# A change to a kernel

A Trainium2 kernel in raw Bass. Each change is traced through the code before it is run; then its result is given, and at the end why.

## The inputs

From the reference program:

~~~python
kernel_name = 'mk_pixart_resid_d4_seqx_r8_13fe7b'
~~~

The reference program's inputs, by name, type and shape:

~~~text
x: float32 [2, 512, 128]
ctx_1024: float32 [2, 77, 128]
condB_tau: float32 [2]
fside_BxS2_0: float32 [2, 77]
condB_pt: float32 [2]
_lenS2: int32 [2]
L0_xcond_Wq: float32 [128, 128]
L0_xcond_bq: float32 [128]
L0_xcond_Wk: float32 [128, 128]
L0_xcond_bk: float32 [128]
L0_xcond_Wv: float32 [128, 128]
L0_xcond_bv: float32 [128]
L0_xcond_Wo: float32 [128, 128]
L0_xcond_bo: float32 [128]
L0_ffn_Wr: float32 [128, 8]
L0_ffn_W1: float32 [8, 128, 512]
L0_ffn_b1: float32 [8, 512]
L0_ffn_W2: float32 [8, 512, 128]
L0_ffn_b2: float32 [8, 128]
L1_xcond_Wq: float32 [128, 128]
L1_xcond_bq: float32 [128]
L1_xcond_Wk: float32 [128, 128]
L1_xcond_bk: float32 [128]
L1_xcond_Wv: float32 [128, 128]
L1_xcond_bv: float32 [128]
L1_xcond_Wo: float32 [128, 128]
L1_xcond_bo: float32 [128]
L1_ffn_router_w: float32 [16, 128]
L1_ffn_gate_up_proj: float32 [16, 128, 256]
L1_ffn_down_proj: float32 [16, 128, 128]
L1_ffn_shared_gate_w: float32 [512, 128]
L1_ffn_shared_up_w: float32 [512, 128]
L1_ffn_shared_down_w: float32 [128, 512]
L2_xcond_W_a: float32 [128, 128]
L2_xcond_W_c: float32 [128, 256]
L2_ffn_sg: float32 [352, 128]
L2_ffn_su: float32 [352, 128]
L2_ffn_sd: float32 [128, 352]
L2_ffn_rg: float32 [7, 352, 128]
L2_ffn_ru: float32 [7, 352, 128]
L2_ffn_rd: float32 [7, 128, 352]
L2_ffn_wr: float32 [7, 128]
L2_ffn_rb: float32 [7]
L3_xcond_Wq: float32 [128, 128]
L3_xcond_bq: float32 [128]
L3_xcond_Wk: float32 [128, 128]
L3_xcond_bk: float32 [128]
L3_xcond_Wv: float32 [128, 128]
L3_xcond_bv: float32 [128]
L3_xcond_Wo: float32 [128, 128]
L3_xcond_bo: float32 [128]
L3_ffn_wqkv: float32 [2, 128, 1536]
L3_ffn_q_scale: float32 [2, 64]
L3_ffn_k_scale: float32 [2, 64]
L3_ffn_wo: float32 [2, 512, 128]
L3_ffn_ln_g: float32 [2, 128]
L3_ffn_ln_b: float32 [2, 128]
L3_ffn_w1: float32 [2, 128, 682]
L3_ffn_b1: float32 [2, 682]
L3_ffn_w2: float32 [2, 341, 128]
L3_ffn_b2: float32 [2, 128]
~~~

## The kernel

This version passes the check below. Parts that the changes do not touch are left out, as marked.

~~~python
from contextlib import ExitStack
import numpy as np
import concourse.bass as bass
from concourse import mybir
F32 = mybir.dt.float32
F32R = mybir.dt.float32r
BF16 = mybir.dt.bfloat16
U32 = mybir.dt.uint32
I32 = mybir.dt.int32
ACT = mybir.ActivationFunctionType
ALU = mybir.AluOpType
AX = mybir.AxisListType
P = 128
B = 2
S = 512
T = B * S
NT = T // P
HT = NT // B
L = 77
EPS = 1e-5
H = 16
DK = P // H
G = 4
HG = H // G
GW = HG * L
NC = -(-H * L // P)
VW = H * (DK + 1)
VG = B * NC // 4
RING = 3
WMAX = 1088
UB = 4
LH = 8
LD = 64
INNER = LH * LD
WIN = 64
QK_SCALE = 8.0
DEPTH = 2
CH3 = 3
L3W = 3 * INNER + 4 * P + 2 * CH3 * P + CH3 * P
C_ID = 0
C_KM = C_ID + P
C_DM = C_KM + HG
C_VM = C_DM + 2
C_IO = C_VM + B * NC * H
C_SH = C_IO + L + 1
C_SE = C_SH + P
C_MS = C_SE + P
NCONST = C_MS + P + WIN
V_BQ = 0
V_BK = V_BQ + 3 * G
V_BV = V_BK + 3 * G
V_B1 = V_BV + 3
V_B2 = V_B1 + 32
V_LG = V_B2 + 8
V_LB = V_LG + DEPTH
# ... lines 56 to 58 left out
V_TAU = V_B23 + DEPTH
V_DEL = V_TAU + B * L
V_PT = V_DEL + B * L
V_RB = V_PT + B
V_QS = V_RB + 8
NVEC = V_QS + DEPTH * 4 * LD
NROW = 3 * P
MOE = ("gelu", "top1", "top2")
def moe_plan():
    plans = []
    first = 0
    for kind, experts, chunks in (("gelu", 8, 4), ("top1", 4 + 16, 1), ("top2", 8, 3)):
        units = [(e, b, c) for e in range(experts) for b in range(B) for c in range(chunks)]
        plans.append(dict(kind=kind, experts=experts, chunks=chunks, first=first, units=units))
        first += experts
    return plans, first
class Count:
    def __init__(self, engine, semaphore):
        self.engine, self.semaphore, self.value = engine, semaphore, 0
    def done(self, instruction):
        self.value += 1
        instruction.then_inc(self.semaphore, 1)
    def wait(self):
        self.engine.wait_ge(self.semaphore, self.value)
def build(nc, d, out, stages):
    plans, n_ring = moe_plan()
    ctx = ExitStack()
    with ctx:
        def sb(name, shape, dt=F32, where=None):
            return (where or ctx).enter_context(nc.sbuf_tensor(name, shape, dt))
        def sem(name):
            return ctx.enter_context(nc.semaphore(name))
        ps = ctx.enter_context(nc.psum_tensor("ps", [P, 8, S], F32))
# ... lines 92 to 102 left out
        rstd = sb("rstd", [P, NT])
        mhalf = sb("mhalf", [P, 16])
        gate = sb("gate", [P, 3, S])
        prod = sb("prod", [P, 3, S])
# ... lines 107 to 189 left out
        kT = sb("kT", [P, 4, T], F32, late)
        qT = sb("qT", [P, 2, LH, P], F32, late)
        v_all = sb("v_all", [P, NT, INNER], F32, late)
        sq = sb("sq", [P, 2, INNER], F32, late)
        r1 = sb("r1", [P, 2, INNER], F32, late)
        r2 = sb("r2", [P, 2, INNER], F32, late)
        qk = sb("qk", [P, 2, 2, INNER], F32, late)
        ssq = sb("ssq", [P, 2, 2 * LH], F32, late)
        rn = sb("rn", [P, 2, 2 * LH], F32, late)
        rq = sb("rq", [P, 2, 2, LH], F32, late)
        mx3 = sb("mx3", [P, 2, LH], F32, late)
        nb3 = sb("nb3", [P, 2, LH], F32, late)
        sum3 = sb("sum3", [P, 2, LH], F32, late)
        rs3 = sb("rs3", [P, 2, LH], F32, late)
        p3 = sb("p3", [P, 2, 2, 2 * P], F32, late)
        pT3 = sb("pT3", [P, 2, 4, P], F32, late)
# ... lines 206 to 209 left out
        s = {n: sem(n) for n in (
# ... lines 211 to 222 left out
            "out_ps", "y_taken", "acc_added", "yT_ps",
            "w3hi_ready", "w3lo_ready", "rope_ready", "q3_ps", "k3_ps", "v3_ps", "sq_ready", "v3_ready", "rot_ready", "kr_ready",
            "ssq_ready", "qk_ready", "qkT_ps", "qkT_ready", "sim_ps", "nb_ready", "p3_ready",
            "pT3_ps", "pT3_even", "pT3_odd", "pv3_ps", "on3_ready", "o3_ps", "ohi_ready", "olo_ready", "o3_out", "x3_added",
            "shift_ps", "hF_ready", "kept", "kept_added",
        )}
        s_w = [s["ld_w0"], s["ld_w1"], s["ld_w2"]]
        ATT_HEAD = (0, 2, 6)
        MOE_HEAD = (1, 3, 5)
# ... lines 232 to 235 left out
        WIDTH = (1024, 384, 1088)
        before = {st: 2 * n for n, st in enumerate(order)}
# ... lines 238 to 246 left out
        LAG = {"gelu": 2, "top1": 3, "top2": 2, "geglu": 2}
        def half(t, b):
            return t[:, b * S:(b + 1) * S]
        def tiles(b):
            return range(HT * b, HT * (b + 1))
        def first_of_group(kind, e, c):
            return c == 0 and (kind != "top1" or e in (0, 4))
        def last_of_group(kind, chunks, e, c):
            return c == chunks - 1 and (kind != "top1" or e in (3, 19))
        def group_of(kind, e, b):
            if kind == "top1":
                return (0 if e < 4 else 2) + b
            return 2 * e + b
        def rows_of(kind, c):
            return 96 if kind == "top2" and c == 2 else P
        def hid_cols(kind, c, up):
            if kind == "gelu":
                return c * P
            if kind == "top1":
                return up * P
            return up * 352 + c * P
        def out_cols(kind, c):
            return {"gelu": 512, "top1": 256, "top2": 704}[kind] + c * P
# ... lines 270 to 306 left out
        def _(pe):
            def three(dst, a_h, a_l, b_h, b_l, start=True, stop=True):
                pe.matmul(dst, a_h, b_h, start=start, stop=False)
                pe.matmul(dst, a_l, b_h, start=False, stop=False)
                return pe.matmul(dst, a_h, b_l, start=False, stop=stop)
            def head(ln, jx):
                for b in range(B):
                    pe.wait_ge(s["xn_ready"], 2 * ln + b + 1)
                    for k, t in enumerate(tiles(b)):
                        last = pe.transpose(bank[6 + b][:, k * P:(k + 1) * P], xn[:, t, :], ident)
                    last.then_inc(s["xT_ps"], 1)
# ... lines 318 to 355 left out
                def scores(t):
                    pe.wait_ge(s["q_lo"], 8 * i + (8 if t >= HT or t == 0 else 4))
                    if t == 0:
                        pe.wait_ge(s["k_ready"], i + 1)
                        pe.wait_ge(s["pool_set"], 3 + i)
                    else:
                        pe.wait_ge(s["sub_done"], NT * i + t)
                    for g in range(G):
                        last = pe.matmul(bank[g][:, 0:GW], qs[:, g, t * P:(t + 1) * P], k_st[:, t // HT, g, :],
                                         start=True, stop=True)
                    last.then_inc(s["score_ps"], 1)
                def turn(t):
                    pe.wait_ge(s["exp_done"], NT * i + t + 1)
                    for k in range(3):
                        n = 3 * (NT * i + t) + k
                        if 3 * t + k >= 2:
                            pe.wait_ge(s["pt_ready"], n - 1)
                        for c in range(4 * k, min(4 * k + 4, NC)):
                            last = pe.transpose(bank[4 + n % 2][:, (c % 4) * P:(c % 4 + 1) * P],
                                                e_sb[:, t % 2, c * P:(c + 1) * P], ident)
                        last.then_inc(s["pt_ps"], 1)
                def values(t):
                    pe.wait_ge(s["pt_ready"], 3 * (NT * i + t) + 3)
                    if t == 0:
                        pe.wait_ge(s["v_ready"], VG * (i + 1))
                    if t > 0:
                        pe.wait_ge(s["on_ready"], NT * i + t)
                    for c in range(NC):
                        last = pe.matmul(bank[7][:, 0:VW], pT[:, t % 2, c * P:(c + 1) * P],
                                         v_bd[:, (t // HT) * NC + c, :, :].rearrange("p h d -> p (h d)"),
                                         start=(c == 0), stop=(c == NC - 1))
                    last.then_inc(s["pv_ps"], 1)
                def turn_out(b):
                    pe.wait_ge(s["on_ready"], NT * i + HT * b + HT)
                    if b == 1:
                        pe.wait_ge(s["x_added"], before[("att", i)] + 1)
                    for k, t in enumerate(tiles(b)):
                        last = pe.transpose(bank[6][:, k * P:(k + 1) * P], on[:, t, :], ident)
                    last.then_inc(s["oT_ps"], 1)
                def project(b):
                    pe.wait_ge(s["oT_lo_ready"], 2 * i + b + 1)
                    pe.wait_ge(s["brow_ready"], i + 1)
                    for k in range(HT):
                        c = slice(k * P, (k + 1) * P)
                        pe.matmul(bank[6][:, c], ones[:, :], brow[:, :], start=True, stop=False)
                        last = three(bank[6][:, c], oT_hi[:, c], oT_lo[:, c], wo_hi[:, :], wo_lo[:, :], start=False)
                    last.then_inc(s["ao_ps"], 1)
# ... lines 403 to 470 left out
                def hid_w(e, c, up):
                    slot, c0 = (p["first"] + e) % RING, hid_cols(kind, c, up)
                    w = slice(c0, c0 + rows_of(kind, c))
                    return w_hi[:, slot, w], w_lo[:, slot, w]
                def out_w(e, c, r):
                    slot, c0 = (p["first"] + e) % RING, out_cols(kind, c)
                    return w_hi[0:r, slot, c0:c0 + P], w_lo[0:r, slot, c0:c0 + P]
# ... lines 478 to 518 left out
            def local(layer):
# ... lines 520 to 543 left out
                def turn_qk(t, what):
                    if what == 0:
                        pe.wait_ge(s["qk_ready"], n0 + t + 1)
                    if 2 * t + what > 0:
                        pe.wait_ge(s["qkT_ready"], 2 * (n0 + t) + what)
                    for c in range(4):
                        last = pe.transpose(bank[5][:, c * P:(c + 1) * P], qk[:, t % 2, what, c * P:(c + 1) * P], ident)
                    last.then_inc(s["qkT_ps"], 1)
                def sim(q):
                    t, pair = divmod(q, 4)
                    w = P + (WIN if t % HT else 0)
                    g = 4 * n0 + q
                    if pair == 0:
                        pe.wait_ge(s["qkT_ready"], 2 * (n0 + t) + 2)
                    if q >= 2:
                        pe.wait_ge(s["p3_ready"], g - 1)
                    for hh in range(2):
                        dst = bank[q % 2][:, hh * 192:hh * 192 + w]
                        pe.matmul(dst, ident_b[:, :], mask[:, P + WIN - w:P + WIN], start=True, stop=False)
                        last = pe.matmul(dst, qT[:, t % 2, 2 * pair + hh, :], kT[:, pair, (t + 1) * P - w:(t + 1) * P],
                                         start=False, stop=True)
                    last.then_inc(s["sim_ps"], 1)
                def turn_p(q):
                    t, pair = divmod(q, 4)
                    g = 4 * n0 + q
                    pe.wait_ge(s["p3_ready"], g + 1)
                    if q >= 2:
                        pe.wait_ge(s["pT3_odd" if q % 2 else "pT3_even"], g // 2)
                    for hh in range(2):
                        for blk in range(0 if t % HT else 1, 2):
                            k = 2 * hh + blk
                            last = pe.transpose(bank[2 + q % 2][:, k * P:(k + 1) * P],
                                                p3[:, q % 2, hh, blk * P:(blk + 1) * P], ident)
                    last.then_inc(s["pT3_ps"], 1)
                def pv(q):
                    t, pair = divmod(q, 4)
                    g = 4 * n0 + q
                    pe.wait_ge(s["pT3_odd" if q % 2 else "pT3_even"], g // 2 + 1)
                    pe.wait_ge(s["v3_ready"], n0 + t + 1)
                    if pair == 0 and t > 0:
                        pe.wait_ge(s["on3_ready"], n0 + t)
                    for hh in range(2):
                        h = 2 * pair + hh
                        blks = range(0 if t % HT else 1, 2)
                        for blk in blks:
# ... lines 589 to 600 left out
                for q in range(4 * NT):
                    t, pair = divmod(q, 4)
                    if pair < 2 and t + 1 < NT:
                        turn_qk(t + 1, pair)
                    if pair < 3 and t + 2 < NT:
                        proj(t + 2, pair)
                    turn_p(q)
                    if q + 2 < 4 * NT:
# ... lines 609 to 614 left out
                def out3(t):
                    pe.wait_ge(s["olo_ready"], n0 + t + 1)
                    if t >= 4:
                        pe.wait_ge(s["x3_added"], n0 + t - 3)
                    for c in range(4):
                        w = slice(3 * INNER + c * P, 3 * INNER + (c + 1) * P)
                        cc = slice(c * P, (c + 1) * P)
                        last = three(bank[4 + t % 4][:, 0:P], o_hi[:, t % 2, cc], o_lo[:, t % 2, cc],
                                     w3_hi[:, w], w3_lo[:, w], start=(c == 0), stop=(c == 3))
                    last.then_inc(s["o3_out"], 1)
# ... lines 625 to 640 left out
                def hid_w(e, c, up):
                    w0 = 4 * INNER + ((1 - up) * CH3 + c) * P
                    return w3_hi[:, w0:w0 + P], w3_lo[:, w0:w0 + P]
                def out_w(e, c, r):
                    w0 = 4 * INNER + (2 * CH3 + c) * P
                    return w3_hi[:, w0:w0 + P], w3_lo[:, w0:w0 + P]
# ... lines 647 to 655 left out
        def _(act):
            step = Count(act, s["act_step"])
            def split_w(n):
                m = 0 if n < 8 else 1 if n < 28 else 2
                act.wait_ge(s_w[n % RING], 16 * (n // RING + 1))
                if n >= RING:
                    act.wait_ge(s["out_ps"], units_through[n - RING])
                act.activation(w_hi[:, n % RING, 0:WIDTH[m]], w_raw[:, n % RING, 0:WIDTH[m]], ACT.Copy)\
                    .then_inc(s["whi_ready"], 1)
            def head(jx):
                for b in range(B):
                    act.wait_ge(s["xT_ps"], 2 * jx + b + 1)
                    act.activation(half(x_hi, b), bank[6 + b], ACT.Copy).then_inc(s["xhi_ready"], 1)
# ... lines 669 to 677 left out
                def out_hi(b):
                    act.wait_ge(s["oT_ps"], 2 * i + b + 1)
                    if b == 1:
                        act.wait_ge(s["ao_ps"], 2 * i + 1)
                    act.activation(oT_hi[:, :], bank[6], ACT.Copy).then_inc(s["oT_hi_ready"], 1)
# ... lines 683 to 740 left out
            def routed(m):
                head(MOE_HEAD[m])
                act.wait_ge(s["rt_sub"], m + 1)
                if m == 1:
                    act.activation(sm[:, 0, :], m8[:, :, 0], ACT.Exp, scale=-1.0).then_inc(s["rt_exp"], 1)
                else:
                    ne = 8 if m == 0 else 7
                    act.activation(lg[:, :, 0:ne], lg[:, :, 0:ne], ACT.Exp).then_inc(s["rt_exp"], 1)
                feed_forward(plans[m]["kind"], m, plans[m]["units"])
# ... lines 750 to 763 left out
            def split_w3(layer, part):
                w = (slice(0, 3 * INNER), slice(3 * INNER, L3W))[part]
                act.wait_ge(s["ld_w3"], 32 * (layer + 1))
                if layer == 1 and part == 1:
                    act.wait_ge(s["out_ps"], unit_base[4])
                act.activation(w3_hi[:, w], w3_raw[:, w], ACT.Copy).then_inc(s["w3hi_ready"], 1)
            def local(layer):
# ... lines 771 to 782 left out
                def square(t, what):
                    act.wait_ge(s[("q3_ps", "k3_ps")[what]], n0 + t + 1)
                    if t > 0 and what == 0:
                        act.wait_ge(s["ssq_ready"], n0 + t)
                    act.activation(sq[:, what, :], bank[6 + what], ACT.Square).then_inc(s["sq_ready"], 1)
                def take_v(t):
                    act.wait_ge(s["v3_ps"], n0 + t + 1)
                    act.activation(v_all[:, t, :], bank[6], ACT.Copy).then_inc(s["v3_ready"], 1)
                def take_qk(t, what):
                    act.wait_ge(s["qkT_ps"], 2 * (n0 + t) + what + 1)
                    src = bank[5].rearrange("p (c n) -> p c n", c=4)
                    if what:
                        act.activation(kT[:, :, t * P:(t + 1) * P], src, ACT.Copy).then_inc(s["qkT_ready"], 1)
                        return
                    if t == 0:
                        act.wait_ge(s["pool_set"], 6)
                    act.activation(qT[0:LD, t % 2, 0:LH:2, :], src[0:LD], ACT.Copy)
                    act.activation(qT[LD:P, t % 2, 1:LH:2, :], src[LD:P], ACT.Copy).then_inc(s["qkT_ready"], 1)
                def exps(q):
                    t, pair = divmod(q, 4)
                    w = P + (WIN if t % HT else 0)
                    g = 4 * n0 + q
# ... lines 805 to 807 left out
                    for hh in range(2):
                        h = 2 * pair + hh
                        last = act.activation(p3[:, q % 2, hh, 2 * P - w:2 * P], bank[q % 2][:, hh * 192:hh * 192 + w],
                                              ACT.Exp, bias=nb3[:, t % 2, h:h + 1], scale=rq[:, t % 2, 0, h:h + 1],
                                              accum_out=sum3[:, t % 2, h:h + 1])
                    last.then_inc(s["p3_ready"], 1)
                def take_p(q):
                    t = q // 4
                    act.wait_ge(s["pT3_ps"], 4 * n0 + q + 1)
                    if q >= 2:
                        act.wait_ge(s["pv3_ps"], 4 * n0 + q - 1)
                    blk = slice(0 if t % HT else 1, 2)
                    src = bank[3].rearrange("p (h k n) -> p h k n", h=2, k=2)[:, :, blk, :]
                    act.activation(pT3[:, 1, :, :].rearrange("p (h k) n -> p h k n", h=2)[:, :, blk, :], src, ACT.Copy)\
                        .then_inc(s["pT3_odd"], 1)
# ... lines 823 to 826 left out
                take_qk(0, 0)
                take_qk(0, 1)
                for q in range(4 * NT):
                    t, pair = divmod(q, 4)
                    exps(q)
                    if q and q % 2 == 0:
                        take_p(q - 1)
                    if pair < 2 and t + 1 < NT:
                        take_qk(t + 1, pair)
                    if pair < 2 and t + 2 < NT:
                        square(t + 2, pair)
                    if pair == 2 and t + 2 < NT:
                        take_v(t + 2)
                take_p(4 * NT - 1)
                if layer == 0 and ("loc", 1) in order:
                    split_w3(1, 0)
                for t in range(NT):
                    act.wait_ge(s["o3_ps"], n0 + t + 1)
                    if t >= 2:
                        act.wait_ge(s["o3_out"], n0 + t - 1)
                    act.activation(o_hi[:, t % 2, :], bank[t % 4], ACT.Copy).then_inc(s["ohi_ready"], 1)
                for b in range(B):
                    act.wait_ge(s["xT_ps"], 2 * jf + b + 1)
                    act.activation(ytmp[:, b, :], bank[6 + b], ACT.Identity, bias=vec[:, V_LB + layer:V_LB + layer + 1],
                                   scale=vec[:, V_LG + layer:V_LG + layer + 1]).then_inc(s["hF_ready"], 1)
                    act.wait_ge(s["hF_ready"], 2 * layer + b + 1)
                    act.activation(half(x_hi, b), ytmp[:, b, :], ACT.Copy).then_inc(s["xhi_ready"], 1)
                feed_forward("geglu", m, [(0, b, c) for b in range(B) for c in range(CH3)])
            if n_ring:
                split_w(0)
            for what, i in order:
                {"att": attention, "moe": routed, "l2x": lambda i: l2_attention(), "loc": local}[what](i)
                if (what, i) == ("att", 0):
                    act.wait_ge(s["gauss_d2"], 1)
                    act.activation(gauss[:, :, :], gauss[:, :, :], ACT.Exp, scale=-1.0 / 128.0)\
                        .then_inc(s["gauss_ready"], 1)
        @block.gpsimd
        def _(pool):
            step = Count(pool, s["pool_step"])
            def split_w(n):
                m = 0 if n < 8 else 1 if n < 28 else 2
                pool.wait_ge(s["whi_ready"], n + 1)
                w = slice(0, WIDTH[m])
                pool.tensor_tensor(w_lo[:, n % RING, w], w_raw[:, n % RING, w], w_hi[:, n % RING, w].bitcast(F32),
                                   ALU.subtract).then_inc(s["wlo_ready"], 1)
            def norm(ln):
                for b in range(B):
                    pool.wait_ge(s["ve_ready"], 2 * ln + b + 1)
                    pool.tensor_tensor(rstd[:, HT * b:HT * b + HT], ve[:, HT * b:HT * b + HT], mhalf[:, 0:HT], ALU.pow)\
                        .then_inc(s["rstd_ready"], 1)
            def attention(i):
                if i > 0:
                    pool.wait_ge(s["x_added"], before[("att", i)])
                step.done(pool.memset(e_sb[:, :, H * L:NC * P], 0.0))
                step.wait()
                pool.memset(qs[96:P, :, :].bitcast(F32), 1.0).then_inc(s["pool_set"], 1)
                pool.wait_ge(s["pool_set"], 3 + i)
                norm(ATT_HEAD[i])
            def routed(m):
                p = plans[m]
                kind, gb, cb = p["kind"], group_base[m], cb_base[m]
                norm(MOE_HEAD[m])
                skip = {"gelu": 0, "top1": 4, "top2": 1}[kind]
                def weights_of(e):
                    w = e - skip
                    if w == 0:
                        pool.wait_ge(s["ld_row"], 64 * (m + 1))
                    if w >= 2:
                        if kind == "top1":
                            pool.wait_ge(s["scaled"], 2 * (w - 1))
                        else:
                            pool.wait_ge(s["y_taken"], gb + 2 * (e - 1))
                    pool.wait_ge(s["wlo_ready"], min(p["first"] + max(e - 1, 0) + 2, n_ring))
                    if kind != "top1" and e >= 3:
                        pool.wait_ge(s["acc_added"], 14 * (m // 2) + 2 * (e - 2))
                    pool.partition_broadcast(cB[:, w % 2, :], crow[32 * (w % 4):32 * (w % 4) + 1, w // 4, :], P)\
                        .then_inc(s["cb_ready"], 1)
                    pool.wait_ge(s["cb_ready"], cb + w + 1)
                def add(e, b):
                    pool.wait_ge(s["y_taken"], gb + 2 * e + b + 1)
                    pool.tensor_tensor(half(acc, b), half(acc, b), ytmp[:, b, :], ALU.add).then_inc(s["acc_added"], 1)
                for e in range(p["experts"]):
                    if p["first"] + e + 1 < n_ring:
                        split_w(p["first"] + e + 1)
                    if e == 0 and skip == 0:
                        weights_of(0)
                    if kind != "top1" and e - 1 >= 1:
                        add(e - 1, 0)
                        add(e - 1, 1)
                    if e + 1 >= skip and e + 1 < p["experts"]:
                        weights_of(e + 1)
                if kind != "top1":
                    add(p["experts"] - 1, 0)
                    add(p["experts"] - 1, 1)
            def split_w3(layer, part):
                w = (slice(0, 3 * INNER), slice(3 * INNER, L3W))[part]
                pool.wait_ge(s["w3hi_ready"], 2 * layer + part + 1)
                pool.tensor_tensor(w3_lo[:, w], w3_raw[:, w], w3_hi[:, w].bitcast(F32), ALU.subtract)\
                    .then_inc(s["w3lo_ready"], 1)
            def local(layer):
                n0 = NT * layer
                if layer == 0:
                    pool.wait_ge(s["x_added"], before[("loc", 0)])
                    norm(7)
                    step.done(pool.memset(p3[:, :, :, 0:WIN], 0.0))
                    step.wait()
                    pool.memset(qT[:, :, :, :], 0.0).then_inc(s["pool_set"], 1)
                    split_w3(0, 0)
                for t in range(NT):
                    n = n0 + t
                    pool.wait_ge(s["kr_ready"], n + 1)
                    if t >= 2:
                        pool.wait_ge(s["qkT_ps"], 2 * n - 2)
                    pool.tensor_tensor(qk[:, t % 2, :, :], r1[:, :, :], r2[:, :, :], ALU.add)
                    pool.wait_ge(s["ssq_ready"], n + 1)
                    step.done(pool.tensor_tensor(rn[:, t % 2, :], ssq[:, t % 2, :], mhalf[:, 0:2 * LH], ALU.pow))
                    step.wait()
                    k = qk[:, t % 2, 1, :].rearrange("p (h d) -> p h d", h=LH)
                    pool.tensor_tensor(k, k, rn[:, t % 2, LH:2 * LH].unsqueeze(2).to_broadcast([P, LH, LD]), ALU.mult)\
                        .then_inc(s["qk_ready"], 1)
                    if t == 1:
                        split_w3(layer, 1)
                if layer == 0 and ("loc", 1) in order:
                    split_w3(1, 0)
                norm(8 + layer)
                if layer == 1:
                    pool.wait_ge(s["xn_ready"], 2 * 9 + 2)
                    pool.wait_ge(s["kept"], 1)
                    pool.tensor_tensor(x[:, :, :], x[:, :, :], kept[:, :, :], ALU.add).then_inc(s["kept_added"], 1)
            pool.memset(mhalf[:, :], -0.5).then_inc(s["pool_set"], 1)
            pool.memset(ones[:, :], 1.0).then_inc(s["pool_set"], 1)
            if n_ring:
                split_w(0)
            for what, i in order:
                {"att": attention, "moe": routed, "l2x": lambda i: norm(L2_HEAD), "loc": local}[what](i)
        @block.vector
        def _(dve):
            step = Count(dve, s["dve_step"])
            def then(instruction):
                step.done(instruction)
                step.wait()
            def split_low(dst, full, upper):
                return dve.tensor_tensor(dst, full, upper.bitcast(F32), ALU.subtract)
            def statistics(b):
                for t in tiles(b):
                    last = dve.bn_stats(stats[:, t, 0:6], x[:, t, :])
                then(last)
            def head(ln, jx, shifted=False):
                for b in range(B):
                    ts = slice(HT * b, HT * b + HT)
                    if shifted:
                        dve.wait_ge(s["shift_ps"], 2 * (ln - 8) + b + 1)
                        for k, t in enumerate(tiles(b)):
                            dve.bn_stats(stats[:, t, 0:6], x[:, t, 0:64])
                            last = dve.bn_stats(stats[:, t, 6:12], bank[b][:, 64 * k:64 * k + 64])
                        then(last)
                    else:
                        statistics(b)
                    for t in tiles(b):
                        last = dve.bn_aggr(mv[:, t, :], stats[:, t, 0:12 if shifted else 6])
                    then(last)
                    dve.tensor_scalar(ve[:, ts], mv[:, ts, 1], EPS, None, ALU.add).then_inc(s["ve_ready"], 1)
                for b in range(B):
                    dve.wait_ge(s["rstd_ready"], 2 * ln + b + 1)
                    for k, t in enumerate(tiles(b)):
                        if shifted:
                            dve.tensor_scalar(xn[:, t, 0:64], x[:, t, 0:64], mv[:, t, 0:1], rstd[:, t:t + 1],
                                              ALU.subtract, ALU.mult)
                            last = dve.tensor_scalar(xn[:, t, 64:P], bank[b][:, 64 * k:64 * k + 64], mv[:, t, 0:1],
                                                     rstd[:, t:t + 1], ALU.subtract, ALU.mult)
                        else:
                            last = dve.tensor_scalar(xn[:, t, :], x[:, t, :], mv[:, t, 0:1], rstd[:, t:t + 1],
                                                     ALU.subtract, ALU.mult)
                    last.then_inc(s["xn_ready"], 1)
                for b in range(B):
                    dve.wait_ge(s["xhi_ready"], 2 * jx + b + 1)
                    full = ytmp[:, b, :] if shifted else bank[6 + b]
                    split_low(half(x_lo, b), full, half(x_hi, b)).then_inc(s["xlo_ready"], 1)
            def x_tiles(b):
                return x[:, HT * b:HT * b + HT, :].rearrange("p t d -> p (t d)")
            def attention(i):
                w = aw[:, i, :]
                dve.wait_ge(s["ld_aw" if i == 0 else "ld_aw_more"], 16)
                dve.tensor_copy(wq_hi[:, :], w[:, 0:384])
                then(dve.tensor_copy(wo_hi[:, :], w[:, 896:1024]))
                split_low(wq_lo[:, :], w[:, 0:384], wq_hi[:, :])
                split_low(wo_lo[:, :], w[:, 896:1024], wo_hi[:, :]).then_inc(s["wsplit"], 1)
                dve.wait_ge(s["k_ps"], i + 1)
                for g in range(G):
                    last = dve.scalar_tensor_tensor(
                        out=k_f[:, g, :], in0=bank[4 + g // 3][0:96, (g % 3) * B * L:(g % 3 + 1) * B * L],
                        scalar=vec[0:96, V_BK + G * i + g:V_BK + G * i + g + 1], in1=tau_s[0:96, :],
                        op0=ALU.add, op1=ALU.mult)
                then(last)
                then(dve.tensor_copy(k_x[:, :, :], k_f[:, :, :]))
                then(split_low(k_x[32:64, :, :], k_f[32:64, :, :], k_x[32:64, :, :]))
                for g in range(G):
                    src = k_x[:, g, :].bitcast(F32).rearrange("p (b k) -> p b k", b=B)
                    last = dve.tensor_tensor(
                        k_st[0:96, :, g, :].rearrange("p b (j k) -> p b j k", j=HG),
                        src.unsqueeze(2).to_broadcast([96, B, HG, L]),
                        cst[0:96, C_KM:C_KM + HG].unsqueeze(1).unsqueeze(3).to_broadcast([96, B, HG, L]), ALU.mult)
                last.then_inc(s["k_ready"], 1)
                for vg in range(VG):
                    dve.wait_ge(s["v_ps"], VG * i + vg + 1)
                    src = bank[(6, 7, 4, 5, 6)[vg]].rearrange("p (c h d) -> p c h d", c=4, h=H)
                    m = cst[:, C_VM + 4 * vg * H:C_VM + 4 * (vg + 1) * H].rearrange("p (c h) -> p c h", c=4)
                    for q in range(4):
                        last = dve.tensor_tensor(v_bd[:, 4 * vg + q, :, 0:DK], src[:, q, :, :],
                                                 m[:, q, :].unsqueeze(2).to_broadcast([P, H, DK]), ALU.mult)
                    last.then_inc(s["v_ready"], 1)
                dve.wait_ge(s["brow_ps"], i + 1)
                dve.tensor_tensor(brow[:, :], bank[7][0:1, 0:P], rows[0:1, i * P:(i + 1) * P], ALU.add)\
                    .then_inc(s["brow_ready"], 1)
                head(ATT_HEAD[i], ATT_HEAD[i])
                for n in range(2 * G):
                    b, g = divmod(n, G)
                    dve.wait_ge(s["q_hi"], 8 * i + n + 1)
                    q = half(qs[64:96, g, :], b)
                    dve.scalar_tensor_tensor(out=q, in0=bank[g][64:96, :], scalar=vec[64:96, V_BQ + G * i + g:V_BQ + G * i + g + 1],
                                             in1=q.bitcast(F32), op0=ALU.add, op1=ALU.subtract).then_inc(s["q_lo"], 1)
                def maximum(t):
                    n = NT * i + t
                    sp_ = ps[:, 0:4, 0:GW].rearrange("p g (j k) -> p g j k", j=HG)
                    m = mx[:, t % 2, :].rearrange("p (g j) -> p g j", g=G)
                    dve.wait_ge(s["score_ps"], n + 1)
                    then(dve.tensor_reduce(m, sp_, AX.X, ALU.max))
                    if t >= 2:
                        dve.wait_ge(s["pt_ps"], 3 * (n - 1))
                    dve.tensor_tensor(e_sb[:, t % 2, 0:H * L].rearrange("p (g j k) -> p g j k", g=G, j=HG), sp_,
                                      m.unsqueeze(3).to_broadcast([P, G, HG, L]), ALU.subtract).then_inc(s["sub_done"], 1)
                def normalise(t):
                    dve.wait_ge(s["pv_ps"], NT * i + t + 1)
                    o = bank[7][:, 0:VW].rearrange("p (h d) -> p h d", h=H)
                    then(dve.reciprocal(rsum[:, t % 2, :], o[:, :, DK]))
                    dve.tensor_tensor(on[:, t, :].rearrange("p (h d) -> p h d", h=H), o[:, :, 0:DK],
                                      rsum[:, t % 2, :].unsqueeze(2).to_broadcast([P, H, DK]), ALU.mult)\
                        .then_inc(s["on_ready"], 1)
                def out_lo(b):
                    dve.wait_ge(s["oT_hi_ready"], 2 * i + b + 1)
                    split_low(oT_lo[:, :], bank[6], oT_hi[:, :]).then_inc(s["oT_lo_ready"], 1)
                def add(b):
                    dve.wait_ge(s["ao_ps"], 2 * i + b + 1)
                    dve.tensor_tensor(x_tiles(b), x_tiles(b), bank[6], ALU.add).then_inc(s["x_added"], 1)
# ... lines 1071 to 1085 left out
                def lower(u, full):
                    r = rows_of(kind, units[u][2])
                    k = (ub + u) % UB
                    split_low(a_lo[0:r, k, :], full[0:r, (ub + u) % 3, :], a_hi[0:r, k, :]).then_inc(s["alo_ready"], 1)
# ... lines 1090 to 1199 left out
                        .then_inc(s["cw_ready"], 1)
                else:
                    then(dve.tensor_tensor(sel[:, 0, :, 0:cols], sel[:, 0, :, 0:cols], sel[:, 1, :, 0:cols], ALU.add))
                    then(dve.tensor_tensor(cw[:, :, 0:cols], sel[:, 0, :, 0:cols], pr[:, :, 0:cols], ALU.mult))
                    then(dve.tensor_reduce(sm[:, 0, :], cw[:, :, 0:cols], AX.X, ALU.add))
                    then(dve.reciprocal(sm[:, 1, :], sm[:, 0, :]))
                    dve.tensor_tensor(cw[:, :, 0:cols], cw[:, :, 0:cols], every(sm[:, 1, :], cols), ALU.mult)\
                        .then_inc(s["cw_ready"], 1)
            def routed(m):
                p = plans[m]
                head(MOE_HEAD[m], MOE_HEAD[m])
                route(m)
                feed_forward(p["kind"], m, p["units"], p["chunks"])
                for b in range(B):
                    dve.wait_ge(s["yT_ps"], 2 * m + b + 1)
                    i_ = dve.tensor_tensor(x_tiles(b), x_tiles(b), bank[2 + b], ALU.add)
                    if m == 1:
                        then(i_)
                        for k, t in enumerate(tiles(b)):
                            i_ = dve.scalar_tensor_tensor(out=x[:, t, :], in0=bank[4 + b][:, k * P:(k + 1) * P],
                                                          scalar=sm[:, 2, t:t + 1], in1=x[:, t, :], op0=ALU.mult, op1=ALU.add)
                    i_.then_inc(s["x_added"], 1)
                dve.wait_ge(s["x_added"], before[("moe", m)] + 2)
            def l2_attention():
                dve.wait_ge(s["ld_l2"], 48)
                dve.memset(m_hi[:, :, L:78].bitcast(F32), 0.0)
                dve.memset(m_lo[:, :, L:78].bitcast(F32), 0.0)
                dve.wait_ge(s["m_ps"], 1)
                m_ps = bank[4][:, 0:B * L].rearrange("p (b k) -> p b k", b=B)
                dve.tensor_copy(m_hi[:, :, 0:L], m_ps)
                then(dve.tensor_copy(wc_hi[:, :], l2w[:, P:3 * P]))
                split_low(wc_lo[:, :], l2w[:, P:3 * P], wc_hi[:, :])
                split_low(m_lo[:, :, 0:L], m_ps, m_hi[:, :, 0:L]).then_inc(s["m_ready"], 1)
                head(L2_HEAD, L2_HEAD)
                every = lambda v: v.unsqueeze(2).to_broadcast([P, HT, L])
                row = lambda v: v.unsqueeze(1).to_broadcast([P, HT, L])
                for b in range(B):
                    ts = slice(HT * b, HT * b + HT)
                    z = sc[:, ts, :]
                    dve.wait_ge(s["s_ps"], b + 1)
                    src = bank[b][:, 0:HT * 78].rearrange("p (t k) -> p t k", t=HT)[:, :, 0:L]
                    then(dve.tensor_tensor(z, src, row(valid[:, b, :]), ALU.mult))
                    then(dve.tensor_tensor(z, z, row(neg[:, b, :]), ALU.add))
                    then(dve.tensor_reduce(l2m[:, 0, ts], z, AX.X, ALU.max))
                    dve.tensor_tensor(z, z, every(l2m[:, 0, ts]), ALU.subtract).then_inc(s["s_sub"], 1)
                dve.wait_ge(s["gauss_ready"], 1)
                for b in range(B):
                    ts = slice(HT * b, HT * b + HT)
                    z, z2 = sc[:, ts, :], sc2[:, ts, :]
                    dve.wait_ge(s["s_exp"], b + 1)
                    then(dve.tensor_reduce(l2m[:, 1, ts], z, AX.X, ALU.add))
                    then(dve.reciprocal(l2m[:, 2, ts], l2m[:, 1, ts]))
                    then(dve.tensor_tensor(z2, z, every(l2m[:, 2, ts]), ALU.mult))
                    dve.tensor_tensor(z2, z2, row(gauss[:, b, :]), ALU.mult).then_inc(s["al_ready"], 1)
                for b in range(B):
                    dve.wait_ge(s["chi_ready"], b + 1)
                    split_low(c_lo[:, b, :], bank[4 + b], c_hi[:, b, :]).then_inc(s["clo_ready"], 1)
                for b in range(B):
                    dve.wait_ge(s["tanh_ready"], b + 1)
                    dve.tensor_tensor(x_tiles(b), x_tiles(b), th[:, b, :], ALU.add).then_inc(s["x_added"], 1)
                dve.wait_ge(s["x_added"], before[("l2x", 0)] + 2)
            def local(layer):
                m, ja, jf = 3 + layer, 7 + 2 * layer, 8 + 2 * layer
                n0 = NT * layer
                if layer == 0:
                    for b in range(B):
                        statistics(b)
                        for t in tiles(b):
                            last = dve.bn_aggr(mv[:, t, :], stats[:, t, 0:6])
                        then(last)
                        dve.tensor_scalar(ve[:, HT * b:HT * b + HT], mv[:, HT * b:HT * b + HT, 1], EPS, None, ALU.add)\
                            .then_inc(s["ve_ready"], 1)
                    dve.tensor_copy(ident_b[:, :], ident)
                    dve.tensor_copy(mask[:, :], cst[:, C_MS:C_MS + P + WIN])
                    dve.wait_ge(s["ld_rope"], 16)
                if layer == 0:
                    dve.wait_ge(s["kept"], 1)
                    for b in range(B):
                        dve.wait_ge(s["rstd_ready"], 2 * 7 + b + 1)
                        for t in tiles(b):
                            last = dve.tensor_scalar(x[:, t, :], x[:, t, :], mv[:, t, 0:1], rstd[:, t:t + 1],
                                                     ALU.subtract, ALU.mult)
                        last.then_inc(s["xn_ready"], 1)
                for k in range(4):
                    v = V_QS + (4 * layer + k) * LD
                    last = dve.tensor_tensor(rope[:, k, :, :], rope_raw[:, k, :, :],
                                             vec[:, v:v + LD].unsqueeze(1).to_broadcast([P, HT, LD]), ALU.mult)
                then(last)
                for b in range(B):
                    c0 = b * S
                    dve.memset(x_hi[64:P, c0:c0 + 1].bitcast(F32), 0.0)
                    dve.memset(x_lo[64:P, c0:c0 + 1].bitcast(F32), 0.0)
                    dve.wait_ge(s["xhi_ready"], 2 * ja + b + 1)
                    split_low(x_lo[0:64, c0:c0 + S], bank[6 + b][0:64, :], x_hi[0:64, c0:c0 + S])
                    split_low(x_lo[64:P, c0 + 1:c0 + S], bank[6 + b][64:P, 0:S - 1], x_hi[64:P, c0 + 1:c0 + S])\
                        .then_inc(s["xlo_ready"], 1)
                def rotate(t, what):
                    dve.wait_ge(s["sq_ready"], 2 * (n0 + t) + what + 1)
                    if what == 0 and t > 0:
                        dve.wait_ge(s["qk_ready"], n0 + t)
                    src = bank[6 + what].rearrange("p (h d) -> p h d", h=LH)
                    swapped = bank[6 + what].rearrange("p (h a d) -> p h a d", h=LH, a=2)[:, :, ::-1, :]
                    c, sn = rope[:, 2 * what, t % HT, :], rope[:, 2 * what + 1, t % HT, :]
                    dve.tensor_tensor(r1[:, what, :].rearrange("p (h d) -> p h d", h=LH), src,
                                      c.unsqueeze(1).to_broadcast([P, LH, LD]), ALU.mult)
                    dve.tensor_tensor(r2[:, what, :].rearrange("p (h a d) -> p h a d", h=LH, a=2), swapped,
                                      sn.rearrange("p (a d) -> p a d", a=2).unsqueeze(1).to_broadcast([P, LH, 2, LD // 2]),
                                      ALU.mult).then_inc(s[("rot_ready", "kr_ready")[what]], 1)
                def norms(t):
                    n = n0 + t
                    if t >= 1:
                        dve.wait_ge(s["qk_ready"], n)
                    then(dve.tensor_reduce(ssq[:, t % 2, :], sq[:, :, :].rearrange("p w (h d) -> p (w h) d", h=LH),
                                           AX.X, ALU.add))
                    dve.tensor_scalar(ssq[:, t % 2, :], ssq[:, t % 2, :], 1e-24, None, ALU.max).then_inc(s["ssq_ready"], 1)
                def query_scale(t):
                    dve.wait_ge(s["qk_ready"], n0 + t + 1)
                    if t >= 2:
                        dve.wait_ge(s["p3_ready"], 4 * (n0 + t) - 4)
                    dve.tensor_scalar(rq[:, t % 2, 0, :], rn[:, t % 2, 0:LH], QK_SCALE, None, ALU.mult)
                    then(dve.tensor_scalar(rq[:, t % 2, 1, :], rn[:, t % 2, 0:LH], -QK_SCALE, None, ALU.mult))
                def maximum(q):
                    t, pair = divmod(q, 4)
                    w = P + (WIN if t % HT else 0)
                    dve.wait_ge(s["sim_ps"], 4 * n0 + q + 1)
                    h = slice(2 * pair, 2 * pair + 2)
                    then(dve.tensor_reduce(mx3[:, t % 2, h],
                                           bank[q % 2][:, 0:384].rearrange("p (h k) -> p h k", h=2)[:, :, 0:w], AX.X, ALU.max))
                    dve.tensor_tensor(nb3[:, t % 2, h], mx3[:, t % 2, h], rq[:, t % 2, 1, h], ALU.mult)\
                        .then_inc(s["nb_ready"], 1)
                def normalise(t):
                    dve.wait_ge(s["pv3_ps"], 4 * (n0 + t) + 4)
                    then(dve.reciprocal(rs3[:, t % 2, :], sum3[:, t % 2, :]))
                    dve.tensor_tensor(on3[:, t, :].rearrange("p (h d) -> p h d", h=LH),
                                      bank[4].rearrange("p (h d) -> p h d", h=LH),
                                      rs3[:, t % 2, :].unsqueeze(2).to_broadcast([P, LH, LD]), ALU.mult)\
                        .then_inc(s["on3_ready"], 1)
                for t in range(2):
                    rotate(t, 0)
                    rotate(t, 1)
                    norms(t)
                query_scale(0)
                maximum(0)
                maximum(1)
                for q in range(4 * NT):
                    t, pair = divmod(q, 4)
                    if pair == 2 and t + 1 < NT:
                        query_scale(t + 1)
                    if q % 2 == 0:
                        dve.wait_ge(s["pT3_ps"], 4 * n0 + q + 1)
                        if q >= 2:
                            dve.wait_ge(s["pv3_ps"], 4 * n0 + q - 1)
                        blk = slice(0 if t % HT else 1, 2)
                        src = bank[2].rearrange("p (h k n) -> p h k n", h=2, k=2)[:, :, blk, :]
                        dve.tensor_copy(pT3[:, 0, :, :].rearrange("p (h k) n -> p h k n", h=2)[:, :, blk, :], src)\
                            .then_inc(s["pT3_even"], 1)
                    if q + 2 < 4 * NT:
                        maximum(q + 2)
                    if pair == 0 and t > 0:
                        normalise(t - 1)
                    if pair < 2 and t + 2 < NT:
                        rotate(t + 2, pair)
                    if pair == 2 and t + 2 < NT:
                        norms(t + 2)
                normalise(NT - 1)
                for t in range(NT + 1):
                    n = n0 + t
                    if t < NT:
                        dve.wait_ge(s["ohi_ready"], n + 1)
                        split_low(o_lo[:, t % 2, :], bank[t % 4], o_hi[:, t % 2, :]).then_inc(s["olo_ready"], 1)
                    if t >= 1:
                        dve.wait_ge(s["o3_out"], n)
                        dve.tensor_tensor(x[:, t - 1, :], x[:, t - 1, :], bank[4 + (t - 1) % 4][:, 0:P], ALU.add)\
                            .then_inc(s["x3_added"], 1)
                dve.wait_ge(s["x3_added"], n0 + NT)
                head(8 + layer, jf, shifted=True)
                feed_forward("geglu", m, [(0, b, c) for b in range(B) for c in range(CH3)], CH3)
                if layer == 1:
                    dve.wait_ge(s["kept_added"], 1)
                for b in range(B):
                    dve.wait_ge(s["yT_ps"], 2 * m + b + 1)
                    dve.tensor_tensor(x_tiles(b), x_tiles(b), bank[2 + b], ALU.add).then_inc(s["x_added"], 1)
                dve.wait_ge(s["x_added"], before[("loc", layer)] + 2)
            dve.wait_ge(s["ld_cst"], 32)
            isq = 1.0 / float(np.sqrt(DK))
            dve.tensor_scalar(tau_s[:, :], vec[:, V_TAU:V_TAU + B * L], isq, None, ALU.mult)
            then(dve.tensor_scalar(del_f[:, :], vec[:, V_DEL:V_DEL + B * L], isq, None, ALU.mult))
            then(dve.tensor_copy(del_h[:, :], del_f[:, :]))
            then(split_low(del_l[:, :], del_f[:, :], del_h[:, :]))
            then(dve.tensor_scalar(del_l[:, :], del_l[:, :], cst[:, C_DM + 1:C_DM + 2], None, ALU.mult))
            then(dve.scalar_tensor_tensor(out=del_x[:, :], in0=del_h[:, :].bitcast(F32), scalar=cst[:, C_DM:C_DM + 1],
                                          in1=del_l[:, :], op0=ALU.mult, op1=ALU.add))
            for b in range(B):
                dve.tensor_copy(k_st[96:P, b, :, :].rearrange("p g (j k) -> p (g j) k", j=HG),
                                del_x[96:P, b * L:(b + 1) * L].unsqueeze(1).to_broadcast([32, H, L]))
            dve.tensor_copy(v_bd[:, :, :, DK], cst[:, C_VM:C_VM + B * NC * H].rearrange("p (c h) -> p c h", h=H))
            dve.wait_ge(s["ld_x"], 16)
            for what, i in order:
                if (what, i) == ("moe", 0):
                    dve.wait_ge(s["ld_rw"], 16)
                    then(dve.tensor_copy(rw_hi[:, :], rw[:, :]))
                    split_low(rw_lo[:, :], rw[:, :], rw_hi[:, :]).then_inc(s["rw_ready"], 1)
                {"att": attention, "moe": routed, "l2x": lambda i: l2_attention(), "loc": local}[what](i)
                if what == "att" and i == 0:
                    dve.wait_ge(s["ld_l2"], 48)
                    pt, index = vec[:, V_PT:V_PT + B], cst[:, C_IO:C_IO + L]
                    dve.tensor_copy(l2s[:, 0:2], slen[:, :])
                    dve.tensor_scalar(l2s[:, 2:4], pt, 16.0, 0.0, ALU.subtract, ALU.max)
                    then(dve.tensor_scalar(l2s[:, 4:6], pt, 16.0, None, ALU.add))
                    then(dve.tensor_tensor(l2s[:, 4:6], l2s[:, 4:6], l2s[:, 0:2], ALU.min))
                    for b in range(B):
                        dve.tensor_scalar(valid[:, b, :], index, l2s[:, 2 + b:3 + b], None, ALU.is_ge)
                        dve.tensor_scalar(neg[:, b, :], index, l2s[:, 4 + b:5 + b], None, ALU.is_le)
                        last = dve.tensor_scalar(gauss[:, b, :], index, pt[:, b:b + 1], None, ALU.subtract)
                    then(last)
                    then(dve.tensor_tensor(valid[:, :, :], valid[:, :, :], neg[:, :, :], ALU.mult))
                    dve.tensor_scalar(neg[:, :, :], valid[:, :, :], 1.0, 1e9, ALU.subtract, ALU.mult)
                    dve.tensor_tensor(gauss[:, :, :], gauss[:, :, :], gauss[:, :, :], ALU.mult).then_inc(s["gauss_d2"], 1)
def constants():
    c = np.zeros((P, NCONST), np.float32)
    r = np.arange(P)
    c[r, C_ID + r] = 1.0
    for j in range(HG):
        c[:96, C_KM + j] = (r[:96] % 32) // DK == j
    c[96, C_DM] = 1.0
    c[97, C_DM + 1] = 1.0
    for k in range(B * NC):
        flat = (k % NC) * P + r
        for h in range(H):
            c[:, C_VM + k * H + h] = flat // L == h
    c[:, C_IO:C_IO + L + 1] = np.arange(L + 1)
    c[r[:-1], C_SH + r[1:]] = 1.0
    c[P - 1, C_SE] = 1.0
    i, j = r[:, None], np.arange(P + WIN)[None, :]
    c[:, C_MS:C_MS + P + WIN] = np.where((j >= i) & (j <= i + WIN), 0.0, -1e30)
    return c
def rotary():
    f = np.float32
    half_idx = np.arange(0, LD, 2, dtype=f)
    inv = (f(1.0) / f(10000.0) ** (half_idx / f(LD))).astype(f)
    t = np.arange(S, dtype=f)
    freqs = t[:, None] * inv[None, :]
    freqs = np.concatenate([freqs, freqs], -1)
    base = (half_idx + f(0.4 * LD)) / f(1.4 * LD)
    power = (t - f(S // 2)) / f(WIN // 2)
    scale = np.power(base[None, :].astype(f), power[:, None]).astype(f)
    scale = np.concatenate([scale, scale], -1)
    sign = np.concatenate([-np.ones(LD // 2, f), np.ones(LD // 2, f)])
    cos, sin = np.cos(freqs), np.sin(freqs) * sign
    tabs = np.stack([cos * scale, sin * scale, cos / scale, sin / scale]).astype(f)
    return np.ascontiguousarray(tabs.reshape(4, HT, P, LD).transpose(2, 0, 1, 3))
def lay_out(a):
    f = np.float32
    d = {"consts": constants(), "rope": rotary()}
    d["x"] = a["x"].reshape(NT, P, P).transpose(1, 0, 2)
    c = a["ctx_1024"]
    cT = c.transpose(2, 0, 1)
    d["ctxT"] = cT.reshape(P, B * L)
    rep = np.zeros((P, B, NC * P), f)
    rep[:, :, :H * L] = np.tile(cT, (1, 1, H))
    d["ctx_rep"] = rep
    d["ctx_n"] = c.transpose(1, 0, 2)
    att = ("L0", "L1", "L3")
    aw = np.zeros((P, 3, 1024), f)
    vec = np.zeros((P, NVEC), f)
    rows = np.zeros((1, NROW), f)
    def stack(w):
        return np.repeat(w.reshape(-1, G, 1, 32), 3, axis=2).reshape(-1, G * 96)
    for i, n in enumerate(att):
        g = lambda k: a[f"{n}_xcond_{k}"]
        aw[:, i, 0:384] = stack(g("Wq").T)
        aw[:, i, 384:768] = stack(g("Wk").T)
        aw[:, i, 768:896] = g("Wv").T
        aw[:, i, 896:1024] = g("Wo").T
# ... lines 1474 to 1538 left out
STAGES = 9
def kernel(**inputs):
    import concourse.bacc as bacc
    from concourse.bass_utils import run_bass_kernel_spmd
    nc = bacc.Bacc("TRN2", target_bir_lowering=False, num_devices=1)
    arrays = {f"in_{k}": v for k, v in lay_out({k: np.asarray(v) for k, v in inputs.items()}).items()}
    d = {k[3:]: nc.dram_tensor(k, v.shape, mybir.dt.from_np(v.dtype), kind="ExternalInput").ap() for k, v in arrays.items()}
    out = nc.dram_tensor("out", (P, NT, P), F32, kind="ExternalOutput").ap()
    build(nc, d, out, STAGES)
    r = run_bass_kernel_spmd(nc, [arrays], core_ids=[0])
    return np.asarray(r.results[0]["out"]).transpose(1, 0, 2).reshape(B, S, P)
~~~

## The check

Each version is built for the chip and then run in the instruction-level simulator with its race detector on. The run must end, and the outputs must be finite and agree with the reference within bounds. A version can fail by a data race, a semaphore race, a deadlock, NaN or inf, wrong values, a read of memory that it has not written, or a refusal by the build. The simulator fills memory that was never written with NaN and refuses most reads of bytes that still belong to an earlier tile. The race detector takes semaphore waits and drains, with what follows from them, as order. Queue order serves between TensorE's matmuls and transposes, except in the row-tile case below; on another engine it does not order a compute instruction's write after an earlier compute instruction's read, whatever the distance. It also counts as data races, when nothing orders them, two engines on one PSUM bank and 32-partition quadrant, reads included; two matmuls from different row tiles of one tiling mode into one bank and quadrant; and two Pool instructions in which different Q7 cores both read or both write the same 16 partitions, the cores being counted from each operand's start partition. A wait on an engine's compute instruction covers its earlier compute instructions. Most reads of SBUF or PSUM bytes last written under another tensor's name are refused, padding included.

## Change 1, to the kernel above

~~~diff
--- before.py
+++ after.py
@@ -934,12 +934,12 @@
                     split_w3(0, 0)
                 for t in range(NT):
                     n = n0 + t
+                    pool.wait_ge(s["ssq_ready"], n + 1)
+                    pool.tensor_tensor(rn[:, t % 2, :], ssq[:, t % 2, :], mhalf[:, 0:2 * LH], ALU.pow)
                     pool.wait_ge(s["kr_ready"], n + 1)
                     if t >= 2:
                         pool.wait_ge(s["qkT_ps"], 2 * n - 2)
-                    pool.tensor_tensor(qk[:, t % 2, :, :], r1[:, :, :], r2[:, :, :], ALU.add)
-                    pool.wait_ge(s["ssq_ready"], n + 1)
-                    step.done(pool.tensor_tensor(rn[:, t % 2, :], ssq[:, t % 2, :], mhalf[:, 0:2 * LH], ALU.pow))
+                    step.done(pool.tensor_tensor(qk[:, t % 2, :, :], r1[:, :, :], r2[:, :, :], ALU.add))
                     step.wait()
                     k = qk[:, t % 2, 1, :].rearrange("p (h d) -> p h d", h=LH)
                     pool.tensor_tensor(k, k, rn[:, t % 2, LH:2 * LH].unsqueeze(2).to_broadcast([P, LH, LD]), ALU.mult)\
@@ -1307,6 +1307,7 @@
                                       ALU.mult).then_inc(s[("rot_ready", "kr_ready")[what]], 1)
                 def norms(t):
                     n = n0 + t
+                    dve.wait_ge(s["sq_ready"], 2 * n + 2)
                     if t >= 1:
                         dve.wait_ge(s["qk_ready"], n)
                     then(dve.tensor_reduce(ssq[:, t % 2, :], sq[:, :, :].rearrange("p w (h d) -> p (w h) d", h=LH),
@@ -1336,8 +1337,8 @@
                         .then_inc(s["on3_ready"], 1)
                 for t in range(2):
                     rotate(t, 0)
+                    norms(t)
                     rotate(t, 1)
-                    norms(t)
                 query_scale(0)
                 maximum(0)
                 maximum(1)
@@ -1357,10 +1358,10 @@
                         maximum(q + 2)
                     if pair == 0 and t > 0:
                         normalise(t - 1)
+                    if pair == 1 and t + 2 < NT:
+                        norms(t + 2)
                     if pair < 2 and t + 2 < NT:
                         rotate(t + 2, pair)
-                    if pair == 2 and t + 2 < NT:
-                        norms(t + 2)
                 normalise(NT - 1)
                 for t in range(NT + 1):
                     n = n0 + t
~~~

### Trace

1. The hunks, in order.
 - Pool `local`: the `pow` (`ssq` to `rn`, slot t%2) and its `ssq_ready` wait move ahead of the `kr_ready` and `qkT_ps` waits. The `qk` add (`r1`, `r2`) now carries `step.done`.
 - DVE `norms`: adds `wait_ge(s["sq_ready"], 2 * n + 2)`.
 - DVE prologue: `norms(t)` goes between `rotate(t, 0)` and `rotate(t, 1)`.
 - DVE main loop: `norms(t + 2)` moves from pair 2 to pair 1, ahead of `rotate(t + 2, 1)` on bank 7.

2. Does the Pool multiply still see both producers? It reads `qk[:, t % 2, 1, :]` from the add and `rn[:, t % 2, LH:2 * LH]` from the `pow`. The only step increment is on the add, which comes after the `pow`. A wait on an engine's compute instruction covers its earlier compute instructions, so `step.wait()` orders both writes. The Trainium skill's GPSIMD page warns that consecutive Pool instructions are no barrier between cores and asks for a semaphore wait; this wait is one. All operands start at partition 0, so each core keeps its own partitions.

3. Is `sq` complete when `norms` reads it? The read covers both halves. Formerly `rotate(t, 1)` supplied `sq_ready >= 2(n0+t)+2`; now the new line asks the same with n = n0+t. For t=0 in layer 0 the value is 2, for t=1 it is 4, for t=7 it is 16; in layer 1 at t=0 it is 18. ACT increments once per `square`, the second half last, so the value covers both halves.

4. Can ACT overwrite `sq` too early? `square(t, 0)` waits `ssq_ready >= n0+t`, incremented by the final `tensor_scalar` (`ALU.max`) in `norms(t-1)`, after `then(tensor_reduce)`. `square(t, 1)` follows on ACT. At layer 1, t=0 has no such wait, but ACT's last `exps` of layer 0 needs `nb_ready`, from after `query_scale(7)` and `norms(7)`. That ordering is by waits (the `nb_ready` wait itself is among lines 805 to 807, and this part is unaltered).

5. Is `ssq` free for the reduce? Slot t%2 was read by Pool at t-2. `norms(t)` waits `qk_ready >= n`, the multiply of t-1, which covers the older `pow`. For t=2: `qk_ready >= 2`. For layer 1 t=0, `query_scale(7)` has already waited for 8.

6. Is `rn` free for the earlier `pow`? Two readers count.
 - Pool's multiply at t-2: `pow(t)` waits `ssq_ready >= n+1`, given by `norms(t)`, which itself waited for the multiply of t-1. This closes the write-after-read that queue order would not.
 - DVE's `query_scale(t-2)`: for t=2 it runs before the loop, and `norms(2)` is at q=1. For t=3, `query_scale(1)` is at q=2 and `norms(3)` at q=5. For t=7, `query_scale(5)` is at q=18, `norms(7)` at q=21. The `ssq_ready` increment covers the earlier read each time.
 The first write in layer 0 takes over possibly reused `late` space. `ssq_ready >= 1` comes after `rotate(0, 0)` and both squares, and Pool has waited `x_added`; only the `rotate(0, 1)` writes drop out of that order.

7. Are `r1`/`r2` safe? Pool's add waits `kr_ready >= n+1`, incremented by the last write of `rotate(t, 1)`, which covers the first half. The overwrite at t+1 begins in `rotate(t+1, 0)` after `qk_ready >= n0+t+1`. The `qk` slot keeps `qkT_ps >= 2n-2` before the add: at t=2 in layer 0 that is 2, both transposes of t=0.

8. `ssq_ready` no longer implies that `rotate(t, 1)` has read bank 7. Does anyone lean on that? The printed waiters are Pool's `pow`, which touches SBUF only, and `square(t+1, 0)`, which reads bank 6. `square(t+1, 1)` reads bank 7 after `k3_ps`, so it depends on `proj`. The waits of `proj` are left out (lines 520 to 543), so whether bank 7 is guarded by `kr_ready` is not visible; nothing printed shows it using `ssq_ready`. `rotate(t, 1)` itself still waits `sq_ready`, past ACT's read of bank 7.

9. Can a cycle form? Prologue: `norms(0)` needs two squares, which need q3 and k3 projections and no `kr_ready` of t=0. `rotate(0, 1)` then gives `kr_ready` 1, Pool gives `qk_ready` 1, and `rotate(1, 0)` and `norms(1)` need just that value. Middle, t=3 at q=5: `norms(3)` needs `qk_ready` 3, already met by `rotate(3, 0)` at q=4, and `sq_ready` 8, which `rotate(3, 1)` needed at the same place. Last, q=21: the values are 7 and 16, likewise. ACT's `square(3, 0)` needs `ssq_ready` 3, now supplied at q=1 instead of q=2, so earlier. Pool's two waits arrive in DVE order, ssq then kr.

10. `query_scale(t+1)` now follows `norms(t+2)`. It reads `rn` slot (t+1)%2, while the released `pow(t+2)` writes slot t%2. Its `qk_ready >= n0+t+2` is on the multiply, covering the `pow`. Values and operand shapes are unchanged, so no build rule is newly met.

11. Weighing: no fault appears in the printed lines. The riskiest new access is the earlier `rn` write by `pow`, closed by `pool.wait_ge(s["ssq_ready"], n + 1)` together with `dve.wait_ge(s["qk_ready"], n)` in `norms`. The remaining doubt is the unseen bank 7 guard in `proj`. The forecast is a pass.

Verdict before the run: it passes the check (chance of passing: 93 in 100).

### Result

The version passed the check.

## Why change 1 passed

A near version failed with a data race:

~~~text
RaceCondition: Single-core race (core 0)
WRITE(sq) without proper synchronization with prior op READ(sq) which is DVE instruction #994, but this WRITE is only synchronized with DVE instructions through #991.
Prior Instruction I-9391 : DVE TensorReduce out=[dt.float32@ssq_set:[[32, 128], [1, 16]]] in=[dt.float32@sq_set:[[1024, 128], [64, 16], [1, 64]]] op=AluOpType.add axis=AxisListType.X  update:S[dve_step]++1
Current Instruction I-6315 : ACT Activation wait:S[k3_ps]>=1 out=[dt.float32@sq_set+512:[[1024, 128], [1, 512]]] in=[dt.float32@ps_set+3584:[[4096, 128], [1, 512]], 0, 1, 0] func=ActivationFunctionType.Square  update:S[sq_ready]++1
~~~

From that version to this one:

~~~diff
--- before.py
+++ after.py
@@ -1308,4 +1308,5 @@
                 def norms(t):
                     n = n0 + t
+                    dve.wait_ge(s["sq_ready"], 2 * n + 2)
                     if t >= 1:
                         dve.wait_ge(s["qk_ready"], n)
~~~

The change puts `norms(t)` ahead of `rotate(t, 1)`, both in the prologue and in the main loop. The reduce in `norms` reads both halves of `sq`. `rotate(t, 0)` waits only for `sq_ready` at `2 * (n0 + t) + 1`, which covers the query half. In the earlier kernel, `rotate(t, 1)` stood before `norms(t)` and waited for one more, so the key half was covered too.

The added `dve.wait_ge(s["sq_ready"], 2 * n + 2)` restores that order: 2 at t=0 and 16 at t=7 in layer 0, and 18 at t=0 in layer 1.

The near version lacks only this line. Its message names the DVE TensorReduce from `sq_set` into `ssq_set` (I-9391) and the ACT Square that writes `sq_set+512` after `k3_ps` reaches 1 (I-6315). That is `norms(0)` against `square(0, 1)`. The reduce had read the key half before the square wrote it, and nothing ordered the two.

The rule, from the check's text and the message, is that two engines' accesses to the same bytes, at least one of them a write, need an order that follows from waits or drains. The earlier Pool `pow` also stays ordered: `ssq_ready` follows the `qk_ready` wait in `norms` (from t=1 on), and a wait on that DVE instruction covers DVE's older `rn` reads.

On a chip. No chip run of this version is shown, and a pass in the simulator leaves that open.

The trace in hindsight. The forecast was right. Step 3 decided it. It asked whether both halves of `sq` are complete, found that `rotate(t, 1)` used to supply the wait, and closed the question with the added line. The near version's message shows this exact pair failing without it. Step 4 leaned on the left-out `nb_ready` wait of `exps`, which it said, and on the unprinted ACT prologue order of the squares. Step 8 left open the bank 7 guard in `proj`. The pass settles both for the simulator, and it settles that no cycle arises from the new wait in step 9. The `pow` moved ahead of `kr_ready` in steps 2 and 6 also ran clean.

To carry over. When a consumer moves ahead of a call on the same engine, list the semaphore waits inside that call which had covered its reads. Check that each half of the buffer it reads is still covered by a wait, with the value recounted.
